# A change to a kernel

A Trainium2 kernel in raw Bass. Each change is traced through the code before it is run; then its result is given, and at the end why.

## The inputs

From the reference program:

~~~python
kernel_name = 'mk_prb_d1_jaxref_r4_495c89'
~~~

The reference program's inputs, by name, type and shape:

~~~text
L0_attn_x: float32 [4, 1024, 512]
L0_attn_log_decay: float32 [16]
L0_attn_Wq: float32 [512, 512]
L0_attn_Wk: float32 [512, 512]
L0_attn_Wv: float32 [512, 512]
L0_attn_Wo: float32 [512, 512]
L0_attn_Wg1: float32 [512, 32]
L0_attn_Wg2: float32 [32, 512]
L0_attn_norm_w: float32 [512]
L0_ffn_Wg: float32 [512, 8]
L0_ffn_w1: float32 [8, 512, 2048]
L0_ffn_w2: float32 [8, 2048, 512]
~~~

## The kernel

This version passes the check below. Parts that the changes do not touch are left out, as marked.

~~~python
from contextlib import ExitStack
import concourse.bass as bass
import numpy as np
from concourse import mybir
F32 = mybir.dt.float32
F32R = mybir.dt.float32r
BF16 = mybir.dt.bfloat16
I32 = mybir.dt.int32
U32 = mybir.dt.uint32
ALU = mybir.AluOpType
ACT = mybir.ActivationFunctionType
AX = mybir.AxisListType
P = 128
BATCH, SEQ, D = 4, 1024, 512
TOKENS = BATCH * SEQ
TILES = TOKENS // P
CHUNKS = SEQ // P
DT = D // P
HEADS, HD = 16, 32
HPG = P // HD
GROUPS = HEADS // HPG
TPG = 4
GT = TPG * P
SUPERS = TILES // TPG
ATTN_UNITS = SUPERS * GROUPS
WSET = ("q", "k", "v", "o")
EPS = 1e-5
EXPERTS, TOP, FF = 8, 2, 2048
# ... lines 29 to 31 left out
FPC = 4
FCHUNKS = FT // FPC
# ... lines 34 to 45 left out
UNITS = 8
UNITS_PER_EXPERT = 2 * FT
WEIGHT_UNITS = 4 * DT
def build(nc, x, log_decay, wq, wk, wv, wo, wg1, wg2, norm_w, w_route, w1, w2, out):
# ... lines 50 to 58 left out
    with ExitStack() as ctx:
# ... lines 60 to 78 left out
        for n in "vqk":
            w_hi[n], w_lo[n] = (asb(f"w{n}_{part}", [P, DT, D], F32R) for part in ("hi", "lo"))
# ... lines 81 to 84 left out
        LOG_HI, LOG_LO = slice(2 * HD, 2 * HD + EXPERTS), slice(2 * HD + EXPERTS, 2 * (HD + EXPERTS))
        LOG_BOTH = slice(LOG_HI.start, LOG_LO.stop)
        logitsT = asb("logitsT", [LOG_BOTH.stop, GT])
        g2_parts = asb("wg2_parts", [P, D], F32R)
        g1T_parts = asb("g1T_parts", [P, GT], F32R)
# ... lines 90 to 97 left out
        before = asb("before", [P, P], BF16)
# ... lines 99 to 116 left out
        tanh_g = asb("tanh_g", [P, GT])
# ... lines 118 to 140 left out
        w_hi["o"], w_lo["o"] = (asb(f"wo_{part}", [P, DT, D], F32R) for part in ("hi", "lo"))
        loading = ExitStack()
        attn_raw = sb("attn_raw", [P, UNITS, D], F32, loading)
# ... lines 144 to 160 left out
        def ffn_chunk(c):
            for name, parts in (("w1_hi", w1_hi), ("w1_lo", w1_lo), ("w2_hi", w2_hi), ("w2_lo", w2_lo)):
                parts[c] = esb(f"{name}{c}", [P, FPC, D], F32R)
# ... lines 164 to 169 left out
            ffn_chunk(c)
        h_hi = [esb(f"h_hi{i}", [P, max(BLOCKS) * P], F32R) for i in range(2)]
        h_lo = [esb(f"h_lo{i}", [P, max(BLOCKS) * P], F32R) for i in range(2)]
        raw = esb("raw_weights", [P, UNITS, D])
        y = esb("y", [P, max(BLOCKS), D])
        x_blocks = esb("x_blocks", [P, D])
        experts_only.close()
# ... lines 177 to 183 stand in the diff
        names = """decays_loaded decay_cols_made small_loaded norm_col_halved consts_made tables_made tables_masked decay_made carry_zero diff_ready
            xn_ready xn_turned xnT_hi_made xnT_lo_made var_ready rstd_ready
            q_projected k_projected v_projected small_projected gate_projected
            q_ready k_ready v_ready g1_hi_made g1_lo_made tanh_ready
            qd_ready kdT_ready kd_turned kd_ready scored masked updated states_ready attended
            gated_ready gated_turned squared mean_sq_ready head_scale_ready normed_ready
            oT_hi_made oT_lo_made out_projected y_ready
            logits_copied logits_turned logits_read takes_ready counted counts_read slots_ready routed
# ... lines 192 to 198 left out
        S = {n: sem(n) for n in names}
# ... lines 200 to 203 left out
        attn_raw_loaded = [sem(f"attn_raw_loaded{i}") for i in range(UNITS)]
        raw_loaded = [sem(f"raw_loaded{i}") for i in range(UNITS)]
# ... lines 206 to 209 left out
        def wait(eng, *pairs):
            for s, v in pairs:
                if v > 0:
                    eng.wait_ge(S[s] if isinstance(s, str) else s, v)
# ... lines 214 to 216 left out
        def expert_blocks(eng, e, main, spare, skipped, used=None):
            used = used or spares_of(eng, e)
            main(0)
            for i in range(SPARES):
                with eng.If(used[i] > 0):
                    spare(1 + i)
                with eng.Else():
                    for name, count in skipped:
                        eng.sem_inc(S[f"{name}{1 + i}"], count)
# ... lines 226 to 253 left out
        def unit_parts(u):
            c, i = u // 8, u % 8
            hi, lo = (w1_hi, w1_lo) if i < FPC else (w2_hi, w2_lo)
            return hi[c][:, i % FPC, :], lo[c][:, i % FPC, :]
        def unit_source(e, u):
            c, i = u // 8, u % 8
            if i < FPC:
                return w1[e].rearrange("(q t d) f -> t q d f", q=QUADS, t=DT)[i, :, :, c * D:(c + 1) * D]
            first = (c * FPC + i % FPC) * P
            return w2[e, first:first + P, :].rearrange("(q d) n -> q d n", q=QUADS)
        def turned_of(u):
            return (turned_odd if u % 2 else turned_even)[:, :]
        def squares_of(u):
            return squares[:, u % 2, :]
        def turned_xn(t):
# ... lines 269 to 277 stand in the diff
        def carried_chunks(u):
            return TPG if u // GROUPS % 2 == 0 else TPG - 1
        def by_chunk(ap):
            return ap.rearrange("p (c s) -> p c s", c=TPG)
        def token_cols(xT, i):
            return xT[:, :, i * P:(i + 1) * P].rearrange("p t (q c) -> p t q c", q=QUADS)
        def by_k_tile(blocks):
            return blocks[:, :].rearrange("p (q t c) -> p t q c", q=QUADS, t=DT)
        @block.sync
        def _(sp):
# ... lines 288 to 294 left out
            def load_residual(t):
                wait(sp, ("y_ready", t - TPG + 1))
                sp.dma_start(x_res[:, t % TPG, :], x_rows[t * P:(t + 1) * P, :]).then_inc(x_res_loaded[t % TPG], 16)
            def store_y(t):
                sp.wait_ge(S["y_ready"], t + 1)
                sp.dma_start(out[t * P:(t + 1) * P, :], y_attn[:, t % 2, :]).then_inc(y_stored[t % 2], 16)
            def store_last_y(nth, j):
                sp.wait_ge(S["y_ready"], TILES - TPG + nth + 1)
                t = TILES - TPG + j
                sp.dma_start(out[t * P:(t + 1) * P, :], x_res[:, j, :]).then_inc(y_stored[t % 2], 16)
            def load_weights(u):
                if u >= UNITS:
                    wait(sp, ("attn_w_lo", u - UNITS + 1))
                w = (wq, wk, wv, wo)[u // DT]
                sp.dma_start(attn_raw[:, u % UNITS, :], w[u % DT * P:(u % DT + 1) * P, :]).then_inc(attn_raw_loaded[u % UNITS], 16)
# ... lines 310 to 312 left out
            for u in range(UNITS):
# ... lines 314 to 322 left out
            for u in range(UNITS, WEIGHT_UNITS):
# ... lines 324 to 326 left out
            def load_unit(e, u):
                wait(sp, ("ffn_lo", UNITS_PER_EXPERT * e + u - UNITS + 1))
                sp.dma_start(raw[:, u % UNITS, :], unit_source(e, u)).then_inc(raw_loaded[u % UNITS], 16)
            for u in range(ATTN_UNITS):
# ... lines 331 to 336 left out
                if u == ATTN_UNITS - GROUPS:
                    sp.wait_ge(S["xn_turned"], TILES)
                    for s in xn_stored:
                        sp.wait_ge(s, 16 * SUPERS)
                    for n in range(UNITS):
# ... lines 342 to 345 left out
                if i == 1 and g > 0:
                    for j in range(TPG):
                        store_y(TPG * (g - 1) + j)
                    if g < SUPERS - 1:
                        store_xn(TPG * (g + 1) + 2)
                        store_xn(TPG * (g + 1) + 3)
                    if g < SUPERS - 2:
                        load_x(TPG * (g + 2) + 2)
                        load_x(TPG * (g + 2) + 3)
                if i == GROUPS - 1:
                    for j in range(TPG):
                        load_residual(TPG * g + j)
                    if g < SUPERS - 2:
                        store_xn(TPG * (g + 2))
                        store_xn(TPG * (g + 2) + 1)
                    if g < SUPERS - 3:
                        load_x(TPG * (g + 3))
                        load_x(TPG * (g + 3) + 1)
            for n in range(UNITS, 2 * UNITS):
# ... lines 365 to 367 left out
            for e in range(EXPERTS):
                for u in range(UNITS if e else 2 * UNITS, UNITS_PER_EXPERT):
                    load_unit(e, u)
                if e < EXPERTS - 1:
                    for u in range(UNITS):
# ... lines 373 to 382 left out
        def _(pool):
# ... lines 384 to 421 left out
            def decayed_k(u):
                pool.wait_ge(S["k_ready"], u + 1)
# ... lines 424 to 428 left out
            def decayed_q(u):
                pool.wait_ge(S["q_ready"], u + 1)
# ... lines 431 to 434 left out
            def mask_tables(first, behind):
                pool.wait_ge(S["tables_made"], behind)
                g_.affine_select(out=intra_decay[:, first:behind, :], in_=intra_decay[:, first:behind, :],
                                 compare_op=ALU.is_ge, fill=0.0, base=0, pattern=[[0, behind - first], [1, P]],
# ... lines 439 to 452 left out
            for first, slots in parts:
                values = unused[:, first:first + slots.shape[2]]
# ... lines 455 to 460 left out
            def route(g, t, i):
                pool.wait_ge(S["slots_ready"], g + 1)
                pool.wait_ge(S["table_init"], 16 * (1 + SPARES))
                pool.indirect_dma_start(table[:, :], bass.IndirectOffsetOnAxis(ap=slot_no[:, t, i:i + 1], axis=0),
                                        record[:, t, i, :], None, bounds_check=EXPERTS * CAP - 1,
                                        oob_is_err=False).then_inc(S["routed"], 16)
            ROUTES = [(t, r) for t in range(TPG) for r in range(TOP)]
            def head_scales(u):
                pool.wait_ge(S["mean_sq_ready"], u + 1)
                g_.tensor_tensor(head_scale[:, u % 2, :], mean_sq[:, u % 2, :], minus_half[:, :], ALU.pow).then_inc(S["head_scale_ready"], 1)
            def first_gathers():
                pool.wait_ge(S["first_rows_ready"], 1)
                for s in xn_stored:
                    pool.wait_ge(s, 16 * SUPERS)
                for i in range(BLOCKS[0]):
                    pool.indirect_dma_start(y[:, i, :], None, xn_dram[:, :],
                                            bass.IndirectOffsetOnAxis(ap=first_row[:, i:i + 1], axis=0),
                                            bounds_check=TOKENS - 1, oob_is_err=False).then_inc(first_gathered[i], 16)
            norm_scale(2)
# ... lines 480 to 492 stand in the diff
                        head_scales(u - 1)
# ... lines 494 to 503 stand in the diff
                if i == GROUPS - 1 and g < SUPERS - 1:
                    if g < SUPERS - 2:
                        norm_scale(2 * (g + 2))
                if u == ATTN_UNITS - 3:
                    first_gathers()
            def gather(e, j, only=None):
                for i in range(BLOCKS[j]) if only is None else only:
                    nth, col = FIRST[j] + i, COLUMN[j] + i
# ... lines 512 to 532 left out
            head_scales(ATTN_UNITS - 1)
# ... lines 534 to 555 left out
        def _(act):
# ... lines 557 to 559 left out
            for i in range(GROUPS):
                a.activation(k_decay[:, i, :], cols_left[:, :], ACT.Exp, scale=ld_col[:, i:i + 1])
                a.activation(q_decay[:, i, :], cols_past[:, :], ACT.Exp, scale=ld_col[:, i:i + 1])
            a.activation(chunk_decay[:, :], ld_col[:, :], ACT.Exp, scale=float(P)).then_inc(S["decay_made"], 1)
            def decay_tables(heads):
                act.wait_ge(S["diff_ready"], 1)
                for h in heads:
                    a.activation(intra_decay[:, h, :], diff[:, :], ACT.Exp, scale=ld_row[:, h:h + 1]).then_inc(S["tables_made"], 1)
            decay_tables(range(HPG))
            def xnT_high(t):
                j = t % TPG
                act.wait_ge(S["xn_turned"], t + 1)
                wait(act, ("k_projected", GROUPS * (t // TPG)))
                a.copy(xnT_hi[:, :, j * P:(j + 1) * P], turned_xn(t)).then_inc(S["xnT_hi_made"], 1)
            def weights_high(n, ts=range(DT)):
                if n == "o":
                    act.wait_ge(S["norm_col_halved"], 1)
                for t in ts:
                    u = WSET.index(n) * DT + t
                    act.wait_ge(attn_raw_loaded[u % UNITS], 16 * (u // UNITS + 1))
                    scale = norm_col[:, t:t + 1] if n == "o" else 1.0
                    a.activation(w_hi[n][:, t, :], attn_raw[:, u % UNITS, :], ACT.Copy, scale=scale).then_inc(S["attn_w_hi"], 1)
            def silu_q(u):
                act.wait_ge(S["q_projected"], u + 1)
                wait(act, ("qd_ready", u))
                a.activation(qT[:, :], proj[0][:, :], ACT.Silu).then_inc(S["q_ready"], 1)
            def silu_k(u):
                act.wait_ge(S["k_projected"], u + 1)
                wait(act, ("kdT_ready", u))
                a.activation(kT[:, :], proj[1][:, :], ACT.Silu).then_inc(S["k_ready"], 1)
# ... lines 590 to 600 stand in the diff
                    act.wait_ge(S["v_projected"], TILES)
                if e == 0 and u == FPC:
                    act.wait_ge(S["q_projected"], ATTN_UNITS)
                if e == 0 and u == UNITS:
                    act.wait_ge(S["y_ready"], TILES)
                    for s in y_stored:
                        act.wait_ge(s, 16 * TILES // 2)
                a.copy(unit_parts(u)[0], raw[:, u % UNITS, :]).then_inc(S["ffn_hi"], 1)
            def oT_high(u):
# ... lines 610 to 612 left out
                a.copy(oT_hi[:, u % GROUPS, :], normed[:, :]).then_inc(S["oT_hi_made"], 1)
# ... lines 614 to 622 left out
                xnT_high(t)
            weights_high("k")
            act.wait_ge(S["small_loaded"], 16 * 7)
            a.copy(small_parts[:, :, GATE_HI], small_raw[:, :, 0:HD]).then_inc(S["small_hi"], 1)
            a.copy(small_parts[:, :, LOG_HI], small_raw[:, :, HD:]).then_inc(S["small_hi"], 1)
            decay_tables(range(HPG, EARLY_TABLES))
            weights_high("v")
# ... lines 630 to 635 stand in the diff
            for t in range(1, TPG):
                silu_v(t)
            def first_high(i):
                act.wait_ge(S["x_turned"], i + 1)
                a.copy(xT_hi[0][:, :, i * P:(i + 1) * P],
                       first_bank[i][:, :].rearrange("p (t c) -> p t c", t=DT)).then_inc(S["xT_hi_made"], 1)
# ... lines 642 to 668 stand in the diff
                    gate_high(g + 1)
                    for j in range(TPG):
                        silu_v(TPG * (g + 1) + j)
                if u == ATTN_UNITS - GROUPS:
                    for n in range(FPC):
                        split_high(0, n)
            for i in range(3):
                first_high(i)
            oT_high(ATTN_UNITS - 3)
            square(ATTN_UNITS - 1)
            oT_high(ATTN_UNITS - 2)
            first_high(3)
            oT_high(ATTN_UNITS - 1)
            def expert(e, follows):
                def rows_out(j):
                    for i in range(0, BLOCKS[j], 2):
# ... lines 685 to 688 left out
                        a.activation(y[:, i, :], y_bank[i][:, :], ACT.Copy, scale=slot_gate[:, col:col + 1]
                                     ).then_inc(S[f"spare_y_by_act{j}" if 0 < j < LAST else "y_by_act"], 1)
                def main(j):
                    n, turn = BLOCKS[j], turns(j, follows)
                    for f in range(FT):
# ... lines 694 to 698 left out
                        for de, u in split_units(j, f, follows):
                            split_high(e + de, u)
# ... lines 701 to 705 left out
                def spare(j):
                    for c in range(FCHUNKS + 1):
# ... lines 708 to 710 left out
                        if c > 0:
                            wait(act, (f"spare_turned{j}", FCHUNKS * e + c))
                            a.copy(h_hi[(c - 1) % 2][:, :], xt_bank[(c - 1) % 2][:, :]).then_inc(S[f"spare_hi_made{j}"], 1)
# ... lines 714 to 718 left out
        def _(dve):
# ... lines 720 to 725 left out
            def norm_pair(pair):
                j = pair % 2 * 2
                for i in (j, j + 1):
                    dve.wait_ge(x_in_loaded[i], 16 * (pair // 2 + 1))
                    last = v_.bn_stats(stats[:, i, :], x_in[:, i, :])
                step(last)
# ... lines 732 to 740 left out
            def xnT_low(t):
                j = t % TPG
                cols = slice(j * P, (j + 1) * P)
                dve.wait_ge(S["xnT_hi_made"], t + 1)
                v_.tensor_tensor(xnT_lo[:, :, cols], turned_xn(t), xnT_hi[:, :, cols].bitcast(F32), ALU.subtract).then_inc(S["xnT_lo_made"], 1)
            def weights_low(n, ts=range(DT)):
                for t in ts:
# ... lines 748 to 750 left out
                    if n == "o":
                        ins = v_.scalar_tensor_tensor(w_lo[n][:, t, :], attn_raw[:, u % UNITS, :], norm_col[:, t:t + 1], hi,
                                                      ALU.mult, ALU.subtract)
                    else:
                        ins = v_.tensor_tensor(w_lo[n][:, t, :], attn_raw[:, u % UNITS, :], hi, ALU.subtract)
                    ins.then_inc(S["attn_w_lo"], 1)
            def gate_low(g):
                dve.wait_ge(S["g1_hi_made"], g + 1)
                hi = g1T_parts[0:HD, :].bitcast(F32)
                v_.tensor_tensor(g1T_parts[2 * HD:3 * HD, :], small_bank(g)[0:HD, :], hi, ALU.subtract)
                v_.tensor_copy(g1T_parts[3 * HD:, :], small_bank(g)[GATE_LO, :]).then_inc(S["g1_lo_made"], 1)
            def mask(u, rs):
                dve.wait_ge(S["scored"], u + 1)
                dve.wait_ge(S["tables_masked"], min(u + 1, 3))
                for r in rs:
                    v_.tensor_tensor(by_chunk(scores[:, r, :]), by_chunk(sc[r][:, :]),
                                     decay_cols(intra_decay[:, u % GROUPS * HPG + r, :]), ALU.mult).then_inc(S["masked"], 1)
            def mean_square(u):
                dve.wait_ge(S["squared"], u + 1)
                step(v_.tensor_reduce(sum_sq[:, :], squares_of(u).rearrange("p (b e) -> p b e", e=HD), AX.X, ALU.add))
# ... lines 771 to 777 stand in the diff
                dve.wait_ge(S["consts_made"], 12 + TPG * TOP)
                wait(dve, ("routed", 16 * TOP * TPG * g))
                for t in range(TPG):
                    last = v_.max(ranked[:, t, :], logits[:, t, :])
                step(last)
                best = ranked[:, :, 0:1]
                v_.tensor_tensor(record[:, :, :, 2:], logits[:, :, :].unsqueeze(2).to_broadcast([P, TPG, TOP, EXPERTS]),
# ... lines 785 to 787 left out
                for t in range(TPG):
                    last = v_.max_index(rank_no[:, t, :], ranked[:, t, :], logits[:, t, :])
                step(last)
# ... lines 791 to 795 left out
            def read_counts(g):
                dve.wait_ge(S["counted"], g + 1)
                dve.wait_ge(S["carry_zero"], 1)
                counts = o_bank[:, COUNTS].rearrange("p (t e) -> p t e", e=EXPERTS)
# ... lines 800 to 809 left out
            def states(u):
# ... lines 811 to 816 left out
                step(v_.tensor_tensor(update[:, 0:n, :], by_chunk(t_bank[:, :])[:, 0:n, :],
                                      same_head[:, :].unsqueeze(1).to_broadcast([P, n, P]), ALU.mult))
                if g % 2 == 0:
                    step(v_.scalar_tensor_tensor(state[:, 2, :], update[:, 0, :], decay, update[:, 1, :], ALU.mult, ALU.add))
                    step(v_.scalar_tensor_tensor(state[:, 3, :], state[:, 2, :], decay, update[:, 2, :], ALU.mult, ALU.add))
                    last = v_.scalar_tensor_tensor(carry[:, i, :], state[:, 3, :], decay, update[:, 3, :], ALU.mult, ALU.add)
                else:
                    step(v_.scalar_tensor_tensor(state[:, 1, :], carry[:, i, :], decay, update[:, 0, :], ALU.mult, ALU.add))
                    step(v_.scalar_tensor_tensor(state[:, 2, :], state[:, 1, :], decay, update[:, 1, :], ALU.mult, ALU.add))
                    last = v_.scalar_tensor_tensor(state[:, 3, :], state[:, 2, :], decay, update[:, 2, :], ALU.mult, ALU.add)
                last.then_inc(S["states_ready"], 1)
            def gate_output(u):
                dve.wait_ge(S["attended"], u + 1)
                dve.wait_ge(S["tanh_ready"], u + 1)
                v_.scalar_tensor_tensor(gated[:, :], tanh_g[:, :], 1.0, o_bank[:, :], ALU.add, ALU.mult).then_inc(S["gated_ready"], 1)
                dve.wait_ge(S["gated_ready"], u + 1)
# ... lines 833 to 844 left out
            def add_residual(t, bank):
                wait(dve, ("out_projected", t + 1), (x_res_loaded[t % TPG], 16 * (t // TPG + 1)),
                     (y_stored[t % 2], 16 * (t // 2)), ("pads_init", 16))
                v_.tensor_tensor(y_attn[:, t % 2, :], bank[:, :], x_res[:, t % TPG, :], ALU.add).then_inc(S["y_ready"], 1)
            def split_low(e, u):
                dve.wait_ge(S["ffn_hi"], UNITS_PER_EXPERT * e + u + 1)
                hi, lo = unit_parts(u)
                v_.tensor_tensor(lo, raw[:, u % UNITS, :], hi.bitcast(F32), ALU.subtract).then_inc(S["ffn_lo"], 1)
# ... lines 853 to 856 left out
            def first_low(i):
                dve.wait_ge(S["xT_hi_made"], i + 1)
                part = slice(i * P, (i + 1) * P)
                v_.tensor_tensor(xT_lo[0][:, :, part], first_bank[i][:, :].rearrange("p (t c) -> p t c", t=DT),
                                 xT_hi[0][:, :, part].bitcast(F32), ALU.subtract).then_inc(S["xT_lo_made"], 1)
            def gather_rows(e):
                dve.wait_ge(S["rec_loaded"], 32 * (e + 1))
                step(v_.tensor_scalar(gather_base[:, :], slot_rec[:, :, 0], float(TOKENS - 1), float(QUADS), ALU.min, ALU.mult))
                for q in range(QUADS):
                    for i in range(QUADS):
                        last = v_.tensor_scalar(gather_row[q * 32:(q + 1) * 32, :, i], gather_base[i * 32:(i + 1) * 32, :],
                                                float(q), None, ALU.add)
                last.then_inc(S["gather_rows_ready"], 1)
# ... lines 870 to 906 left out
            for i in range(HPG):
                rows = slice(i * HD, (i + 1) * HD)
                hi = g2_hi[rows, :].bitcast(F32)
                if i == 1:
                    ins = v_.tensor_tensor(g2_parts[rows, :], g2_raw[rows, :], hi, ALU.subtract)
                else:
                    ins = v_.tensor_copy(g2_parts[rows, :], hi)
                ins.then_inc(S["small_lo"], 1)
            v_.tensor_scalar(norm_col[:, :], norm_col[:, :], 0.5, None, ALU.mult).then_inc(S["norm_col_halved"], 1)
            gate_low(0)
# ... lines 917 to 923 left out
            for u in range(ATTN_UNITS):
# ... lines 925 to 933 left out
                states(u)
                if u > 1:
                    turn_back(u - 2)
                if i == 2 and g < SUPERS - 1:
                    for j in range(TPG):
                        xnT_low(TPG * (g + 1) + j)
                elif u > 1:
# ... lines 941 to 946 stand in the diff
                if u == ATTN_UNITS - 3:
                    first_rows()
                if i == 1 and g > 0:
                    add_residual(TPG * (g - 1), proj[0])
                    if g < SUPERS - 1:
                        norm_pair(2 * (g + 1) + 1)
                    add_residual(TPG * (g - 1) + 1, proj[1])
                    if g == SUPERS - 1:
                        for n in range(FPC):
                            split_low(0, n)
                    add_residual(TPG * (g - 1) + 2, proj[0])
                    add_residual(TPG * (g - 1) + 3, proj[1])
                    if g < SUPERS - 1:
                        normalise(TPG * (g + 1) + 2)
                        normalise(TPG * (g + 1) + 3)
# ... lines 962 to 968 stand in the diff
                        norm_pair(2 * (g + 2))
                    read_counts(g + 1)
                    give_slots(g + 1)
                    if g == SUPERS - 2:
                        v_.tensor_scalar(spare_used[:, 0, :], taken[0:1, :], float(MAIN), None, ALU.is_gt)
                        v_.tensor_scalar(spare_used[:, 1, :], taken[0:1, :], float(MAIN + P), None, ALU.is_gt).then_inc(S["spare_known"], 1)
                    else:
                        normalise(TPG * (g + 2))
                        normalise(TPG * (g + 2) + 1)
            scale_heads(ATTN_UNITS - 2)
            turn_back(ATTN_UNITS - 2)
            mean_square(ATTN_UNITS - 1)
            oT_low(ATTN_UNITS - 2)
            for i in range(1, BLOCKS[0] - 1):
                first_low(i)
            split_low(0, FPC)
            split_low(0, FPC + 1)
            first_low(BLOCKS[0] - 1)
            scale_heads(ATTN_UNITS - 1)
            turn_back(ATTN_UNITS - 1)
            oT_low(ATTN_UNITS - 1)
            for n in range(FPC + 2, UNITS):
                split_low(0, n)
            def add_last_residuals(js):
                for j in js:
                    wait(dve, ("out_projected", TILES - TPG + j + 1), (x_res_loaded[j], 16 * SUPERS))
                    v_.tensor_tensor(x_res[:, j, :], last_out_bank[j][:, :], x_res[:, j, :], ALU.add).then_inc(S["y_ready"], 1)
# ... lines 996 to 1039 left out
        def _(pe):
            mm = nc.tensor.matmul
            def product(dest, left, right, k_tiles=1, at=lambda ap, t: ap, at_r=None, between=lambda i: None):
# ... lines 1043 to 1046 left out
                for t in range(k_tiles):
                    for l, r in passes:
                        last = mm(dest, at(left[l], t), at_r(right[r], t), start=(i == 0), stop=(i == n - 1))
                        i += 1
                        between(i)
                return last
            def turn(dest, source, tiles):
                for t in range(tiles):
                    last = nc.tensor.transpose(dest[:, t * P:(t + 1) * P], source[:, t * P:(t + 1) * P], ident[:, :])
                return last
            slab = lambda ap, t: ap[:, t, :]
            xnT, oT = (xnT_hi, xnT_lo), (oT_hi, oT_lo)
            def project(n, u, bank, done, between=lambda i: None):
                cols = slice(u % GROUPS * P, (u % GROUPS + 1) * P)
                product(bank[:, :], (w_hi[n], w_lo[n]), xnT, DT, lambda ap, t: ap[:, t, cols], slab,
                        between).then_inc(S[done], 1)
            def project_v(t, between=lambda i: None):
                cols = slice(t % TPG * P, (t % TPG + 1) * P)
                product(v_bank(t)[:, :], xnT, (w_hi["v"], w_lo["v"]), DT, lambda ap, s: ap[:, s, cols], slab,
                        between).then_inc(S["v_projected"], 1)
            def project_small(g):
                for t in range(DT):
                    for part in xnT:
                        last = mm(small_bank(g)[0:LOG_BOTH.stop, :], small_parts[:, t, :], part[:, t, :],
                                  start=(t == 0 and part is xnT_hi), stop=(t == DT - 1 and part is xnT_lo))
                last.then_inc(S["small_projected"], 1)
            def weights_arrive(n):
                first = WSET.index(n) * DT
                pe.wait_ge(S["attn_w_lo"], first + 1)
                return lambda i: wait(pe, ("attn_w_lo", first + i // 3 + 1)) if i % 3 == 0 and i < 3 * DT else None
            def turn_xn(g, bank_free=lambda j: None):
                for j in range(TPG):
                    pe.wait_ge(S["xn_ready"], TPG * g + j + 1)
                    bank_free(j)
                    turn((xn_bank if g else first_xn_bank)[j], xn[:, j, :], DT).then_inc(S["xn_turned"], 1)
            def score(u):
                pe.wait_ge(S["q_ready"], u + 1)
                pe.wait_ge(S["k_ready"], u + 1)
                wait(pe, ("masked", HPG * u))
                if u % GROUPS == GROUPS - 1 and u < ATTN_UNITS - 1:
                    pe.wait_ge(S["xnT_lo_made"], TPG * (u // GROUPS + 1) + 2)
                for c in range(TPG):
                    part = slice(c * P, (c + 1) * P)
                    for r in range(HPG):
                        rows = slice(r * HD, (r + 1) * HD)
                        last = mm(sc[r][:, part], kT[rows, part], qT[rows, part], start=True, stop=True)
# ... lines 1093 to 1102 stand in the diff
                pe.wait_ge(S["takes_ready"], g + 1)
                wait(pe, ("gated_ready", GROUPS * g))
                first = COUNTS.start
                mm(o_bank[:, first:first + TPG * EXPERTS], before[:, :], takes[:, :, :].rearrange("p t e -> p (t e)"),
                   start=True, stop=False, skip_group_check=True)
                for j in range(TPG):
                    part = slice(first + (j + 1) * EXPERTS, first + (TPG + 1) * EXPERTS)
                    last = mm(o_bank[:, part].rearrange("p (t e) -> p t e", e=EXPERTS), ones[:, :],
                              takes[:, j:j + 1, :].to_broadcast([P, TPG - j, EXPERTS]),
                              start=False, stop=(j == TPG - 1), skip_group_check=True)
                last.then_inc(S["counted"], 1)
            def turn_kd(u):
                pe.wait_ge(S["kdT_ready"], u + 1)
                wait(pe, ("states_ready", u))
# ... lines 1117 to 1127 stand in the diff
                        last = mm(t_bank[rows, c * P + r * HD:c * P + (r + 1) * HD], kd[:, c, rows],
                                  v[:, c, i * P + r * HD:i * P + (r + 1) * HD], start=True, stop=True)
                last.then_inc(S["updated"], 1)
            def attend(u):
                g, i = u // GROUPS, u % GROUPS
                pe.wait_ge(S["counts_read"], g + 1)
                pe.wait_ge(S["states_ready"], u + 1)
                pe.wait_ge(S["qd_ready"], u + 1)
                if g % 2 == 0:
                    first = 1
                    before_chunk = [None, update[:, 0, :], state[:, 2, :], state[:, 3, :]]
                else:
                    first = 0
                    before_chunk = [carry[:, i, :], state[:, 1, :], state[:, 2, :], state[:, 3, :]]
                for c in range(first, TPG):
                    part = slice(c * P, (c + 1) * P)
                    mm(o_bank[:, part], before_chunk[c], qdT[:, part], start=(c == first), stop=False, skip_group_check=True)
                pe.wait_ge(S["masked"], HPG * (u + 1))
                for c in range(TPG):
                    part = slice(c * P, (c + 1) * P)
                    for r in range(HPG):
                        rows = slice(r * HD, (r + 1) * HD)
                        last = mm(o_bank[rows, part], v[:, c, i * P + r * HD:i * P + (r + 1) * HD], scores[:, r, part],
                                  start=False, stop=(c == TPG - 1 and r == HPG - 1), skip_group_check=True)
                last.then_inc(S["attended"], 1)
            def project_out(j, bank, ks, start, stop, last_ready=None):
                part = slice(j * P, (j + 1) * P)
                for t in ks:
                    if t == GROUPS - 1 and last_ready:
                        wait(pe, ("oT_lo_made", last_ready))
                    for l, r in ((0, 0), (0, 1), (1, 0)):
                        last = mm(bank[:, :], oT[l][:, t, part], (w_hi["o"], w_lo["o"])[r][:, t, :],
                                  start=(start and t == ks[0] and l == r == 0), stop=(stop and t == ks[-1] and l == 1))
                if stop:
                    last.then_inc(S["out_projected"], 1)
            def turn_first(i):
                pe.wait_ge(first_gathered[i], 16)
                for t in range(DT):
                    for q in range(QUADS):
                        rows, first = slice(q * HD, (q + 1) * HD), q * P + t * HD
                        last = mm(first_bank[i][rows, t * P:(t + 1) * P], y[:, i, first:first + HD], ident[:, :], start=True, stop=True)
                last.then_inc(S["x_turned"], 1)
            pe.wait_ge(S["consts_made"], 6)
            def first_q_high(j):
                cols = slice(j * P, (j + 1) * P)
                pe.wait_ge(S["xnT_hi_made"], j + 1)
                for t in range(DT):
                    pe.wait_ge(S["attn_w_hi"], t + 1)
                    mm(proj[0][:, cols], w_hi["q"][:, t, 0:P], xnT_hi[:, t, cols], start=(j == t == 0), stop=False,
                       skip_group_check=True)
            turn_xn(0, lambda j: first_q_high(j - 2) if j > 1 else None)
            for j in range(TPG - 2, TPG):
                first_q_high(j)
            def project_first(n, bank, done, passes, starts=True):
                first = WSET.index(n) * DT
                for nth, (w_part, x_part, t) in enumerate(passes):
                    pe.wait_ge(S["attn_w_lo" if w_part is w_lo else "attn_w_hi"], first + t + 1)
                    pe.wait_ge(S["xnT_lo_made" if x_part is xnT_lo else "xnT_hi_made"], TPG)
                    last = mm(bank[:, :], w_part[n][:, t, 0:P], x_part[:, t, :], start=(starts and nth == 0),
                              stop=(nth == len(passes) - 1), skip_group_check=not starts)
                last.then_inc(S[done], 1)
# ... lines 1189 to 1191 left out
            project_first("q", proj[0], "q_projected", lo_hi[:2] + hi_lo + lo_hi[2:], False)
            project_first("k", proj[1], "k_projected", hi_hi + hi_lo + lo_hi)
            pe.wait_ge(S["small_lo"], 2)
            project_small(0)
            project_v(0, weights_arrive("v"))
            turn_logits(0)
            project_v(1)
# ... lines 1199 to 1233 stand in the diff
                        if j == 0:
                            pe.wait_ge(S["q_ready"], u + 2)
                            wait(pe, ("oT_lo_made", TPG * g - 1))
                        elif j == 1:
                            pe.wait_ge(S["k_ready"], u + 2)
                        else:
# ... lines 1240 to 1264 stand in the diff
            for i in range(3):
                turn_first(i)
            project_out(2, last_out_bank[2], (0,), True, False)
            attend(u)
            project_out(3, last_out_bank[3], (0,), True, False)
            pe.wait_ge(S["oT_lo_made"], u - 1)
            for j in range(TPG):
# ... lines 1272 to 1277 left out
            pe.wait_ge(S["gated_ready"], u + 1)
            def finish_out():
                pe.wait_ge(S["oT_lo_made"], ATTN_UNITS)
                for j in range(TPG):
                    project_out(j, last_out_bank[j], (GROUPS - 1,), False, True)
            def expert(e, follows):
                def banks_read(j):
                    if e == j == 0:
                        pe.wait_ge(S["y_ready"], TILES - 1)
                    wait(pe, *evicted(e, j))
                def main(j):
                    n = BLOCKS[j]
                    xT = (xT_hi[j], xT_lo[j])
                    def up(f):
                        if j == 0 and f % FPC == 0:
                            pe.wait_ge(S["ffn_lo"], UNITS_PER_EXPERT * e + 8 * (f // FPC) + FPC)
                        c = f // FPC
                        cols = slice(f % FPC * P, (f % FPC + 1) * P)
                        product(h_bank[f % 2][:, 0:n * P], (w1_hi[c], w1_lo[c]), xT, DT,
                                lambda ap, t: ap[:, t, cols], lambda ap, t: ap[:, t, :]).then_inc(S["h_done"], 1)
                    def down_part(f, i):
                        part, c = slice(i * P, (i + 1) * P), f // FPC
                        hi, lo = h_parts(e, j, f)
                        for l, (hx, wx) in enumerate(((hi, w2_hi), (hi, w2_lo), (lo, w2_hi))):
                            last = mm(y_bank[i][:, :], hx[:, part], wx[c][:, f % FPC, :],
                                      start=(f == 0 and l == 0), stop=(f == FT - 1 and l == 2))
                        if f == FT - 1:
                            last.then_inc(S["y_done"], 1)
                    def down(f):
# ... lines 1307 to 1309 left out
                        if j == 0 and f % FPC == 0:
                            pe.wait_ge(S["ffn_lo"], UNITS_PER_EXPERT * e + 8 * (f // FPC + 1))
# ... lines 1312 to 1319 left out
                    for f in range(FT):
# ... lines 1321 to 1325 left out
                        elif f > 0:
# ... lines 1327 to 1331 left out
                def spare(j):
                    pe.wait_ge(S["xT_lo_made"], SLOT_TILES * (e + 1))
                    for c in range(FCHUNKS + 2):
# ... lines 1335 to 1337 left out
                        if 0 < c <= FCHUNKS:
                            wait(pe, (f"spare_h_ready{j}", FCHUNKS * e + c))
                            turn(xt_bank[(c - 1) % 2], xg[:, (c - 1) % 2, :], FPC).then_inc(S[f"spare_turned{j}"], 1)
                        if c > 1:
# ... lines 1342 to 1345 left out
                            for f in range(FPC):
                                part = slice(f * P, (f + 1) * P)
                                for l, (hx, wx) in enumerate(((h_hi, w2_hi), (h_hi, w2_lo), (h_lo, w2_hi))):
                                    last = mm(y_bank[0][:, :], hx[d % 2][:, part], wx[d][:, f, :],
                                              start=(d == f == l == 0), stop=(d == FCHUNKS - 1 and f == FPC - 1 and l == 2))
                    last.then_inc(S[f"spare_y_done{j}"], 1)
# ... lines 1352 to 1370 left out
~~~

## The check

Each version is built for the chip and then run in the instruction-level simulator with its race detector on. The run must end, and the outputs must be finite and agree with the reference within bounds. A version can fail by a data race, a semaphore race, a deadlock, NaN or inf, wrong values, a read of memory that it has not written, or a refusal by the build. The simulator fills memory that was never written with NaN and refuses most reads of bytes that still belong to an earlier tile.

## Change 1, to the kernel above

~~~diff
--- before.py
+++ after.py
@@ -177,7 +177,7 @@
         banks = [ctx.enter_context(nc.psum_tensor(f"bank{i}", [P, D], F32)) for i in range(8)]
         proj, sc, o_bank, t_bank = banks[0:2], banks[2:6], banks[6], banks[7]
         y_bank, xt_bank, h_bank = [banks[0], banks[1], banks[6], banks[7]], banks[2:4], banks[4:6]
-        first_xn_bank, first_small_bank, first_v_bank, xn_bank = sc, sc[0], sc[1:], [sc[0], sc[1], proj[0], proj[1]]
+        first_xn_bank, first_small_bank, first_v_bank, xn_bank = sc, sc[0], sc[1:], [sc[0], sc[1], proj[1], proj[0]]
         last_out_bank, first_bank = [proj[0], proj[1], sc[0], t_bank], [sc[1], sc[2], sc[3], sc[1]]
         LAST_Y = [0, 1, 3, 2]
         LOGITS, COUNTS = slice(0, TPG * 2 * EXPERTS), slice(TPG * 2 * EXPERTS, (3 * TPG + 1) * EXPERTS)
@@ -269,9 +269,11 @@
             bank = (first_xn_bank if t < TPG else xn_bank)[t % TPG]
             return bank[:, :].rearrange("p (t c) -> p t c", t=DT)
         def small_bank(g):
-            return proj[0] if g else first_small_bank
+            return proj[1] if g else first_small_bank
+        def gate_bank(u):
+            return proj[0] if u < ATTN_UNITS - 1 else proj[1]
         def v_bank(t):
-            return first_v_bank[t] if t < TPG - 1 else proj[1 - t % 2]
+            return first_v_bank[t] if t < TPG - 1 else proj[t % 2]
         EARLY_TABLES = 2 * HPG
         def decay_cols(table_row):
             return table_row.unsqueeze(1).to_broadcast([P, TPG, P])
@@ -480,13 +482,10 @@
             norm_scale(3)
             for u in range(ATTN_UNITS):
                 g, i = u // GROUPS, u % GROUPS
-                ahead = 5 if g else 3
                 if i == 0:
                     pool.wait_ge(S["scored"], u + 1)
-                    for t, r in ROUTES[:ahead]:
+                    for t, r in ROUTES[:2]:
                         route(g, t, r)
-                if u > 1 and i > 0:
-                    head_scales(u - 1)
                 if u < ATTN_UNITS - 1:
                     decayed_k(u + 1)
                     if u > 0 and i == 0:
@@ -494,10 +493,8 @@
                     decayed_q(u + 1)
                 if u == 0:
                     mask_tables(EARLY_TABLES, HEADS)
-                if u == 1:
-                    head_scales(0)
                 if i == 0:
-                    for t, r in ROUTES[ahead:]:
+                    for t, r in ROUTES[2:]:
                         route(g, t, r)
                 if i == 1 and 0 < g < SUPERS - 1:
                     norm_scale(2 * (g + 1) + 1)
@@ -590,11 +587,13 @@
             def silu_v(t):
                 act.wait_ge(S["v_projected"], t + 1)
                 a.activation(v[:, t % TPG, :], v_bank(t)[:, :], ACT.Silu).then_inc(S["v_ready"], 1)
+            def copy_logits(g):
+                act.wait_ge(S["small_projected"], g + 1)
+                a.copy(logitsT[LOG_BOTH, :], small_bank(g)[LOG_BOTH, :]).then_inc(S["logits_copied"], 1)
             def gate_high(g):
                 act.wait_ge(S["small_projected"], g + 1)
                 a.copy(g1T_parts[0:HD, :], small_bank(g)[0:HD, :])
                 a.copy(g1T_parts[HD:2 * HD, :], small_bank(g)[0:HD, :]).then_inc(S["g1_hi_made"], 1)
-                a.copy(logitsT[LOG_BOTH, :], small_bank(g)[LOG_BOTH, :]).then_inc(S["logits_copied"], 1)
             def split_high(e, u):
                 act.wait_ge(raw_loaded[u % UNITS], 16 * (FPC * e + u // UNITS + 1))
                 if e == 0 and u == 0:
@@ -630,6 +629,7 @@
             a.copy(g2_hi[:, :], g2_raw[:, :]).then_inc(S["small_hi"], 1)
             silu_q(0)
             silu_k(0)
+            copy_logits(0)
             gate_high(0)
             silu_v(0)
             weights_high("o")
@@ -642,27 +642,33 @@
             def turned_high(m, j, i):
                 act.wait_ge(S["x_turned"], m + 1)
                 a.copy(token_cols(xT_hi[j], i), by_k_tile(x_blocks)).then_inc(S["xT_hi_made"], 1)
-            for u in range(ATTN_UNITS):
-                g, i = u // GROUPS, u % GROUPS
+            def copy_kd(u):
                 act.wait_ge(S["kd_turned"], u + 1)
                 n = carried_chunks(u)
                 a.copy(kd[:, 0:n, :], by_chunk(t_bank[:, :])[:, 0:n, :]).then_inc(S["kd_ready"], 1)
+            copy_kd(0)
+            for u in range(ATTN_UNITS):
+                g, i = u // GROUPS, u % GROUPS
                 act.wait_ge(S["gate_projected"], u + 1)
                 wait(act, ("gated_ready", u))
-                a.activation(tanh_g[:, :], proj[1][:, :], ACT.Tanh, scale=0.5).then_inc(S["tanh_ready"], 1)
+                a.activation(tanh_g[:, :], gate_bank(u)[:, :], ACT.Tanh, scale=0.5).then_inc(S["tanh_ready"], 1)
                 if u == 0:
                     decay_tables(range(EARLY_TABLES, HEADS))
                 if u > 0:
                     square(u - 1)
                 if u < ATTN_UNITS - 1:
+                    silu_k(u + 1)
                     silu_q(u + 1)
-                    if u == ATTN_UNITS - 2:
-                        for n in range(FPC, UNITS):
-                            split_high(0, n)
-                    silu_k(u + 1)
                 if i == 2 and g < SUPERS - 1:
                     for j in range(TPG):
                         xnT_high(TPG * (g + 1) + j)
+                if i == GROUPS - 1 and g < SUPERS - 1:
+                    copy_logits(g + 1)
+                if u < ATTN_UNITS - 1:
+                    copy_kd(u + 1)
+                if u == ATTN_UNITS - 2:
+                    for n in range(FPC, UNITS):
+                        split_high(0, n)
                 if 1 < u < ATTN_UNITS - 1:
                     oT_high(u - 2)
                 if i == GROUPS - 1 and g < SUPERS - 1:
@@ -771,7 +777,7 @@
                 v_.tensor_scalar(mean_sq[:, u % 2, :], sum_sq[:, :], 1.0 / (4 * HD), EPS, ALU.mult, ALU.add).then_inc(S["mean_sq_ready"], 1)
             def read_logits(g):
                 dve.wait_ge(S["logits_turned"], g + 1)
-                both = o_bank[:, LOGITS].rearrange("p (t part e) -> p t e part", part=2, e=EXPERTS)
+                both = t_bank[:, LOGITS].rearrange("p (t part e) -> p t e part", part=2, e=EXPERTS)
                 v_.tensor_reduce(logits[:, :, :], both, AX.X, ALU.add).then_inc(S["logits_read"], 1)
             def choose(g):
                 dve.wait_ge(S["logits_read"], g + 1)
@@ -941,6 +947,8 @@
                     oT_low(u - 2)
                 if u == ATTN_UNITS - 1:
                     first_low(0)
+                if i == GROUPS - 1 and g < SUPERS - 1:
+                    gate_low(g + 1)
                 gate_output(u)
                 if i == 2 and g < SUPERS - 1:
                     oT_low(u - 2)
@@ -962,7 +970,6 @@
                     else:
                         first_used = spares_of(dve, 0)
                 if i == GROUPS - 1 and g < SUPERS - 1:
-                    gate_low(g + 1)
                     read_logits(g + 1)
                     choose(g + 1)
                     if g < SUPERS - 2:
@@ -1093,10 +1100,11 @@
                 last.then_inc(S["scored"], 1)
             def turn_logits(g):
                 pe.wait_ge(S["logits_copied"], g + 1)
-                wait(pe, ("gated_ready", GROUPS * g))
+                if g > 0:
+                    pe.wait_ge(S["kd_ready"], GROUPS * g + 1)
                 for j in range(TPG):
                     first = LOGITS.start + j * 2 * EXPERTS
-                    last = nc.tensor.transpose(o_bank[:, first:first + 2 * EXPERTS], logitsT[LOG_BOTH, j * P:(j + 1) * P],
+                    last = nc.tensor.transpose(t_bank[:, first:first + 2 * EXPERTS], logitsT[LOG_BOTH, j * P:(j + 1) * P],
                                                ident[LOG_BOTH, LOG_BOTH])
                 last.then_inc(S["logits_turned"], 1)
             def count(g):
@@ -1117,11 +1125,12 @@
                 turn(t_bank, kdT, carried_chunks(u)).then_inc(S["kd_turned"], 1)
             def project_gate(u):
                 cols = slice(u % GROUPS * P, (u % GROUPS + 1) * P)
-                mm(proj[1][:, :], g2_parts[:, cols], g1T_parts[:, :], start=True, stop=True).then_inc(S["gate_projected"], 1)
+                mm(gate_bank(u)[:, :], g2_parts[:, cols], g1T_parts[:, :], start=True, stop=True).then_inc(S["gate_projected"], 1)
             def update_states(u):
                 g, i = u // GROUPS, u % GROUPS
                 pe.wait_ge(S["kd_ready"], u + 1)
                 pe.wait_ge(S["v_ready"], TPG * (g + 1))
+                pe.wait_ge(S["logits_read"], g + 1)
                 for c in range(carried_chunks(u)):
                     for r in range(HPG):
                         rows = slice(r * HD, (r + 1) * HD)
@@ -1199,35 +1208,42 @@
             project_v(2)
             pe.wait_ge(S["consts_made"], 12)
             count(0)
-            pe.wait_ge(S["q_ready"], 1)
+            pe.wait_ge(S["k_ready"], 1)
             project_v(3)
+            pe.wait_ge(S["logits_read"], 1)
+            turn_kd(0)
             pe.wait_ge(S["g1_lo_made"], 1)
             pe.wait_ge(S["v_ready"], TPG - 1)
             for u in range(ATTN_UNITS - 1):
                 g, i = u // GROUPS, u % GROUPS
                 score(u)
-                turn_kd(u)
                 if i == 0:
+                    update_states(u)
                     pe.wait_ge(S["g1_lo_made"], g + 1)
-                    wait(pe, ("v_ready", TPG * g + TPG - 1))
                 if u == 0:
                     pe.wait_ge(S["small_lo"], 2 + HPG)
+                pe.wait_ge(S["q_ready"], u + 1)
                 if i == 2:
-                    wait(pe, ("y_ready", TPG * g))
+                    wait(pe, ("y_ready", TPG * (g - 1) + TPG - 1))
                 if i == GROUPS - 1:
                     pe.wait_ge(S["xnT_lo_made"], TPG * (g + 2))
                 project_gate(u)
-                pe.wait_ge(S["q_ready"], u + 1)
-                if i == 0:
-                    pe.wait_ge(S["v_ready"], TPG * (g + 1))
+                pe.wait_ge(S["k_ready"], u + 1)
+                if i == 2:
+                    wait(pe, ("y_ready", TPG * g))
+                project("k", u + 1, proj[1], "k_projected")
+                pe.wait_ge(S["tanh_ready"], u + 1)
                 project("q", u + 1, proj[0], "q_projected")
-                update_states(u)
-                pe.wait_ge(S["tanh_ready"], u + 1)
-                project("k", u + 1, proj[1], "k_projected")
                 if i == 2 and g < SUPERS - 1:
                     pe.wait_ge(S["masked"], HPG * (u + 1))
-                    turn_xn(g + 1, lambda j: pe.wait_ge(S["q_ready" if j == 2 else "k_ready"], u + 2) if j > 1 else None)
+                    turn_xn(g + 1, lambda j: pe.wait_ge(S["k_ready" if j == 2 else "q_ready"], u + 2) if j > 1 else None)
+                if i == GROUPS - 1:
+                    pe.wait_ge(S["k_ready"], u + 2)
+                    project_small(g + 1)
+                turn_kd(u + 1)
                 attend(u)
+                if i < GROUPS - 1:
+                    update_states(u + 1)
                 if i == 1 and g > 0:
                     pe.wait_ge(S["attn_w_lo"], WEIGHT_UNITS)
                     for j in range(TPG):
@@ -1240,25 +1256,22 @@
                             wait(pe, ("y_ready", TPG * (g - 1) + j - 1))
                         project_out(j, proj[j % 2], range(GROUPS), True, True, GROUPS * g if j == 0 else None)
                 if i == GROUPS - 1:
+                    turn_logits(g + 1)
                     pe.wait_ge(S["q_ready"], u + 2)
-                    project_small(g + 1)
-                    pe.wait_ge(S["k_ready"], u + 2)
                     project_v(TPG * (g + 1))
                     pe.wait_ge(S["g1_lo_made"], g + 2)
-                    turn_logits(g + 1)
                     project_v(TPG * (g + 1) + 1)
                     pe.wait_ge(S["v_ready"], TPG * (g + 1) + 1)
                     project_v(TPG * (g + 1) + 2)
-                    count(g + 1)
                     pe.wait_ge(S["v_ready"], TPG * (g + 1) + 2)
                     project_v(TPG * (g + 1) + 3)
+                    count(g + 1)
             u = ATTN_UNITS - 1
             score(u)
-            turn_kd(u)
+            pe.wait_ge(S["k_ready"], u + 1)
             project_gate(u)
             pe.wait_ge(S["oT_lo_made"], u - 2)
             project_out(0, last_out_bank[0], (0,), True, False)
-            update_states(u)
             pe.wait_ge(S["tanh_ready"], u + 1)
             project_out(1, last_out_bank[1], (0,), True, False)
             pe.wait_ge(S["masked"], HPG * (u + 1))
~~~

### Trace

1. The hunks in order.
 - Banks: `xn_bank` swaps `proj[0]` and `proj[1]`. `small_bank(g>0)` becomes `proj[1]`, `gate_bank` is new, and `v_bank` parity flips.
 - Pool: `ahead` goes and ROUTES split at 2. `if u > 1 and i > 0: head_scales(u - 1)` and `if u == 1: head_scales(0)` are both removed.
 - Act: `copy_logits` leaves `gate_high`. `copy_kd` runs one unit ahead, `silu_k` precedes `silu_q`, and `split_high` moves.
 - DVE: `read_logits` reads `t_bank`, and `gate_low(g + 1)` moves before `gate_output(u)`.
 - PE: logits go to `t_bank`, the gate goes to `gate_bank`, and `update_states` gains a `logits_read` wait. The loop is reordered: k before q, `turn_kd(u + 1)` early, `update_states(u + 1)` after `attend(u)`, and `count` last.

2. Constants: TILES = 4096/128 = 32, SUPERS = 8, GROUPS = 16/4 = 4, so ATTN_UNITS = 32. u runs 0..31 and i = u % 4.

3. Prologue, banks. `project_v(3)` writes `v_bank(3)`. 3 < TPG-1 is false, so the bank is `proj[3 % 2]` = `proj[1]`. Its last reader is `silu_k(0)`, and PE waits `k_ready` 1. That is ordered. `project_gate(0)` writes `proj[0]`, last read by `silu_q(0)`, behind `pe.wait_ge(S["q_ready"], 1)`. `project("k", 1)` then overwrites `proj[1]`. Has `silu_v(3)` read it? `update_states(0)` earlier on PE waits `v_ready` 4, which closes it.

4. Prologue, `t_bank`. `turn_logits(0)` writes it after `logits_copied` 1, and DVE reads it and raises `logits_read`. `turn_kd(0)` stands behind `pe.wait_ge(S["logits_read"], 1)`. `copy_kd(0)` reads the bank, and `update_states(0)` waits `kd_ready` 1. The placing of `read_logits(0)` on DVE is left out (917 to 923), but the count wait orders the access. `transpose` into PSUM and a DVE reduce from it are legal operands.

5. Score banks at u = 0. `score(0)` writes `sc[0..3]`. `sc[0]` was read by `copy_logits(0)` and the gate copies: `logits_copied` 1 and `g1_lo_made` 1 were both waited for. `sc[1..3]` were read by `silu_v(0..2)`, behind `v_ready` 3. These are ordered.

6. Body of u = 0 on PE: score(0), update_states(0), gate(0) into `proj[0]`, k(1) into `proj[1]`. Then it waits `tanh_ready` 1 and runs q(1) into `proj[0]`, `turn_kd(1)`, `attend(0)` and `update_states(1)`. `turn_kd(1)` waits `kdT_ready` 2 and `states_ready` 1. Pool runs `decayed_k(1)` after `k_ready` 2, which `silu_k(1)` gives once k(1) is done. Act then does `copy_kd(1)` after `kd_turned` 2. Can these cycle? DVE `states(0)` depends on `updated` 1, already issued before, so there is no cycle. `kd` overwritten by `copy_kd(1)` is safe from `update_states(0)`, because `kd_turned` 2 comes from a later PE matmul and MATMULs complete in program order.

7. Does `states(1)` overwrite `update` while `attend(0)` reads it? The `updated` 2 matmul follows `attend(0)` on PE, so it is ordered if `states` waits on `updated`; that line is in 811 to 816, left out.

8. Pool, head scales. The function is `pool.wait_ge(S["mean_sq_ready"], u + 1)`, then one pow into `head_scale[:, u % 2, :]` with `.then_inc(S["head_scale_ready"], 1)`. Who called it before?
 - u = 1 gave head_scales(0).
 - u = 2 and 3 gave 1 and 2.
 - u = 4 (i == 0, the call under `if u > 0 and i == 0:`) gave 3.
 - u = 5 to 7 gave 4 to 6, and so on to 30 at u = 31, with `head_scales(ATTN_UNITS - 1)` after the loop.
 That makes 32 increments.

9. Who calls it now? The two removed blocks have no replacement in the diff. The Pool loop body is printed in full, as hunk lines plus the tail up to `first_gathers()`. What remains is u = 4, 8, ..., 28, giving units 3, 7, ..., 27 (seven calls), and the final one for 31. That is eight increments instead of 32, and units 0, 1 and 2 are never computed. Has another engine taken the work over? No hunk on Act or DVE adds a pow or a `head_scale_ready` increment.

10. The consumer is DVE `scale_heads(u)`, called for example as `scale_heads(ATTN_UNITS - 2)`. Its body is in lines 833 to 844, left out and unchanged. It must take `head_scale` from Pool. The semaphore named for that is `head_scale_ready`, whose one-per-unit count fits a wait of u + 1. At unit 0 it would wait for 1 while the value is 0.

11. Can the first surviving increment arrive? Pool's first call is at u = 4, after `pool.wait_ge(S["scored"], 5)`, and it then needs `mean_sq_ready` 4. DVE must get through `mean_square(3)`, but it stands at `scale_heads(0)`, before `turn_back(0)` of u = 2. With DVE stopped, `gated_ready`, `masked` and `states_ready` stop near 2. PE `score(u)` waits `("masked", HPG * u)` and `turn_kd` waits `("states_ready", u)`, so PE never reaches `score(4)`. `scored` does not reach 5 and Pool never arrives at its call. The wait closes on itself: DVE on Pool, Pool on PE, PE on DVE.

12. Could the skipped indices be harmless if the wait were absent? Then the DVE would read `head_scale` slots that nothing has written for unit 0. That is a failure as well, only of another kind. The passing version's ordering between Pool and DVE requires some wait, so the hang is the stronger reading.

13. Later places, briefly. At i == 3, `project_small(g + 1)` into `proj[1]` waits `k_ready` u + 2, and `turn_logits` waits `kd_ready` 4g + 1 before writing `t_bank`. `update_states` waits `logits_read`. `project_v(4g+4)` uses `proj[0]` behind `q_ready`, and the next uses `proj[1]` behind `g1_lo_made` and the logits copy. These look ordered, and they lie beyond the stop anyway.

14. Weighing: steps 3 to 7 show no printed fault among the accesses before unit 2. The missing `head_scales` calls starve `head_scale_ready` on every schedule, at about the second unit. The forecast is a deadlock. The remaining doubt is the unseen wait inside `scale_heads`; without it the result would be unwritten or unordered data.

Verdict before the run: it deadlocks (chance of passing: 3 in 100).

### Result

The version deadlocked.

~~~text
DeadlockException: Deadlock detected!
simulate(): machine quiescent with 16 timeline(s) still parked — deadlock:
  Core 0: DVE waits for PL, PL waits for PE, PE waits for DVE.
  The program has branches, so an instruction said to be still to come may never run.
  Core 0: DVE is stuck at I-5961 (TensorTensor, kernel.py:842): head_scale_ready (Sem140) is 0 and must be >= 1. PL I-1049 (TensorTensor, kernel.py:472) would add 1, but comes 14 instructions after I-1022, where PL is stuck; 7 more instructions would add to it.
  Core 0: PL is stuck at I-1022 (TensorTensor, kernel.py:435): attended (Sem135) is 2 and must be >= 3. PE I-10271 (Matmult, kernel.py:1159) would add 1, but comes 23 instructions after I-10245, wh
~~~

## Trying a fix

Steps 8 to 11 found it: DVE needs `head_scale_ready` 1 and has 0. The message puts Pool earlier than step 11 did, at a wait for `attended` 3. Every unit's scale must therefore precede `decayed_q(u + 1)`, with unit 30's call outside the bounded branch.

~~~diff
--- before.py
+++ after.py
@@ -489,6 +489,7 @@
                 if u < ATTN_UNITS - 1:
                     decayed_k(u + 1)
-                    if u > 0 and i == 0:
-                        head_scales(u - 1)
+                if u > 0:
+                    head_scales(u - 1)
+                if u < ATTN_UNITS - 1:
                     decayed_q(u + 1)
                 if u == 0:
~~~

Loop units 1 to 31 now give scales 0 to 30, and the call after the loop gives 31: 32 increments. `decayed_k(u + 1)` still comes first, so `turn_kd(u + 1)` is not held by a scale. The scale needs only the previous unit's output, likely squared and averaged before `states(u)`. Remaining risk: an ordering fault in the reordered banks beyond unit 2, or a left-out wait. The printed bank handovers look ordered, so a pass is likely. Chance of passing: 84 in 100.

The patched version passed the check.

The run confirms the repair as a whole in the simulator, not on a chip. It cures the fault and keeps the new route split. "Every unit's scale must therefore precede `decayed_q(u + 1)`" is too strong: before the change `head_scales(0)` followed `decayed_q(2)`, and unit 30's scale has no such call after it. That Pool stood in `decayed_q(3)` is likely, since its body is left out. That `turn_kd(u + 1)` "is not held by a scale" is too strong as well: from u = 2 on, Pool issues `head_scales(u - 2)` before `decayed_k(u + 1)`, and only the scale of unit u - 1 comes after it. The printed DVE loop does not show the call of `mean_square`, so its place before `states(u)` is inferred.

## Why change 1 failed

A wait can end only if its increment does not itself depend on that wait. The code and the message show the rule broken here. Before the change, `if u > 1 and i > 0:`, `if u == 1:` and the surviving `if u > 0 and i == 0:` together issued scales 0 to 30, and the call after the loop issued 31. The change leaves eight calls, and Pool reaches the first only past its wait for `attended` 3, which needs PE and so the stopped DVE.

A chip would be harmed too (not run): the Trainium skill's page "Debugging Trainium Hangs" lists unsatisfiable semaphore waits as a usual cause of hangs.

The trace in hindsight. The forecast of a deadlock was right, and steps 8 to 11 decided it. Step 11 is false in putting `masked` near 2: it rises by 4 a unit, and the completed `attend(1)` already needed 8. It also left unnoticed that Pool parks earlier and never gets as far as the `scored` 5 wait. Step 13's "`kd_ready` 4g + 1" holds only for the helper's own g: with the loop's g, which the rest of that step uses, the call is `turn_logits(g + 1)` and the wait is for 4g + 5. Step 10 guessed the wait in the left-out `scale_heads` body, and the message bears it out. Step 7 rested on a left-out line in `states`; the patched version passed, which fits that guess but does not show the line.

To carry over. When calls that raise a semaphore are moved or removed, count the surviving increments against the consumer's waits, starting from unit 0, and check that no increment stands behind a wait that itself depends on it.
